# A change to a kernel

A Trainium2 kernel in Tile. Each change is traced through the code before it is run; then its result is given, and at the end why.

## The inputs

The reference program's inputs, by name, type and shape:

~~~text
x: float32 [2708, 128]
adj: float32 [2708, 2708]
L0_gnn_W: float32 [128, 128]
L1_gnn_msg_w: float32 [128, 256]
L1_gnn_msg_b: float32 [128]
L1_gnn_upd_w: float32 [128, 256]
L1_gnn_upd_b: float32 [128]
L1_gnn_ln_w: float32 [128]
L1_gnn_ln_b: float32 [128]
~~~

## The kernel

This version passes the check below.

~~~python
from contextlib import ExitStack
import numpy as np
import concourse.bass as bass
import concourse.tile as tile
from concourse import mybir
from concourse.masks import make_identity
from concourse._compat import with_exitstack
F32 = mybir.dt.float32
U32 = mybir.dt.uint32
BF16 = mybir.dt.bfloat16
I32 = mybir.dt.int32
AF = mybir.ActivationFunctionType
OP = mybir.AluOpType
AX = mybir.AxisListType
P = 128
BALL_EPS = 1e-5
MIN_NORM = 1e-15
DEN_EPS = 1e-10
LN_EPS = 1e-5
MAGIC = 1597463007.0
FAR = 6.103033
BREAKS = (11, 18)
CHUNKS = [(0, 10), (10, 17), (17, 22)]
GROUPS = [(0, 8), (8, 6), (14, 4), (18, 2), (20, 2)]
EARLY = 8
FETCH = 14
SPLIT, BITS = 10, 16
RING = 7
def group_of(b):
    if b == 0:
        return [
            [(0, 1, 8), (1, 2, 8)],
            [(2, 4, 8), (4, 6, 4), (6, 8, 4)],
            [(8, 10, 4), (10, 12, 4), (12, 14, 4), (14, 16, 4)],
            [(16, 19, 4), (19, 22, 4)],
        ]
    s = [4, 2, 2, 1] if b == 1 else [2, 1, 1, 1] if b < 9 else [1] * 4
    return [[(0, 4, s[0]), (4, 10, s[1]), (10, 16, s[2]), (16, 22, s[3])]]
TILES = [6, 6, 5, 3, 8, 7, 5, 5, 4, 4, 4, 4, 4, 3, 3, 4, 3, 3, 3, 3, 3, 3, 3, 2, 1]
LATE = [0, 0, 4, 3, 3, 3, 2, 2, 2, 2, 2, 2, 2, 1, 2, 2, 2, 2, 2, 2, 2, 2, 2, 1, 1]
SPAN = 8192.0
def lists():
    out, t, c = [], 0, 0
    for b in range(22):
        for groups in group_of(b):
            n, late = TILES[len(out)], LATE[len(out)]
            wa = 8 * sum(g[2] for g in groups if g[0] < SPLIT)
            wb = 8 * sum(g[2] for g in groups if g[0] >= SPLIT)
            wa, wb = wa + 8 * (wa > 0), wb + 8 * (wb > 0)
            out.append((b, groups, c, wa, wb, t, n, late))
            t += n
            c += wa + wb
    return out, t, c
@with_exitstack
def hyperbolic_then_message_kernel(
    ctx: ExitStack,
    tc: tile.TileContext,
    adj: bass.AP,
    adj_t: bass.AP,
    x_nm: bass.AP,
    x_t: bass.AP,
    pack: bass.AP,
    table: bass.AP,
    out: bass.AP,
):
    nc = tc.nc
    N, D = adj.shape[0], P
    assert N % 2 == 0
    NB = (N + P - 1) // P
    NP = NB * P
    rows = [min(P, N - b * P) for b in range(NB)]
    full = NB if rows[-1] == P else NB - 1
    LISTS, NT, NC = lists()
    CMAX = max(v[3] + v[4] for v in LISTS)
    NL = len(LISTS)
    TMAX = max(TILES)
    const = ctx.enter_context(tc.tile_pool(name="const", bufs=1))
    big = ctx.enter_context(tc.tile_pool(name="big", bufs=1))
    sc = ctx.enter_context(tc.tile_pool(name="sc", bufs=1))
    ps = ctx.enter_context(tc.tile_pool(name="ps", bufs=2, space=bass.MemoryType.PSUM))
    pk = const.tile([P, pack.shape[1]], F32, name="pk")
    nc.scalar.dma_start(pk, pack)
    w0_sb, wT, rowvec, o = pk[:, :D], pk[:, D : 5 * D].rearrange("p (i d) -> p i d", d=D), {}, 5 * D
    for name in ("ub", "lw", "lb", "mbr"):
        rowvec[name] = pk[:, o : o + D]
        o += D
    mb, dg = pk[:, o : o + 1], pk[:, o + 1 : o + 1 + NB]
    xT = big.tile([P, NP], F32, name="xT")
    x_sb = big.tile([P, NB, D], F32, name="x_sb")
    for q, (to, of) in enumerate(((xT, x_t), (x_sb.rearrange("p b d -> p (b d)"), x_nm))):
        for h in range(2):
            s = slice(h * NP // 2, (h + 1) * NP // 2)
            nc.sync.dma_start(to[:, s], of[:, s])
    ident = const.tile([P, P], F32, name="ident")
    make_identity(nc, ident)
    ones = const.tile([P, P], F32, name="ones")
    nc.gpsimd.memset(ones, 1.0)
    nhalf = const.tile([P, 1], F32, name="nhalf")
    nc.gpsimd.memset(nhalf, -0.5)
    ones_b = const.tile([P, P], BF16, name="ones_b")
    nc.gpsimd.memset(ones_b, 1.0)
    tri = const.tile([P, P], BF16, name="tri")
    nc.gpsimd.affine_select(
        tri, ones_b, pattern=[[1, P]], compare_op=OP.is_gt, fill=0.0, base=0, channel_multiplier=-1
    )
    loose = dict(allow_small_or_imprecise_dtypes=True)
    iota = const.tile([P, TMAX * P], F32, name="iota")
    nc.gpsimd.iota(iota, pattern=[[1, TMAX * P]], base=0, channel_multiplier=0, **loose)
    iotaN = const.tile([P, P], F32, name="iotaN")
    nc.gpsimd.tensor_scalar(iotaN, iota[:, :P], float(N), 1.0, op0=OP.mult, op1=OP.add)
    nc.gpsimd.tensor_scalar_add(iota, iota, 0.5)
    place = const.tile([P, TMAX], F32, name="place")
    nc.gpsimd.iota(place, pattern=[[P, TMAX]], base=1, channel_multiplier=1, **loose)
    nc.gpsimd.tensor_scalar(place, place, SPAN, float(BITS * P), op0=OP.mult, op1=OP.add)
    zs = []
    for i in range(2):
        z = const.tile([P, CMAX + 1], F32, name=f"z{i}")
        nc.gpsimd.iota(z[:, 0:1], pattern=[[0, 1]], base=0, channel_multiplier=1, **loose)
        nc.gpsimd.tensor_scalar(z[:, 0:1], z[:, 0:1], float(N), 1.0, op0=OP.mult, op1=OP.add)
        zs.append(z)
    key = const.tile([P, BITS], I32, name="key")
    nc.gpsimd.iota(key, pattern=[[-1, BITS]], base=127 + 23, channel_multiplier=0)
    nc.vector.tensor_scalar(key, key, 23, None, op0=OP.logical_shift_left)
    kd = const.tile([P, BITS, P], BF16, name="kd")
    nc.gpsimd.affine_select(
        kd,
        key.bitcast(F32).unsqueeze(2).to_broadcast([P, BITS, P]),
        pattern=[[0, BITS], [-1, P]],
        compare_op=OP.is_equal,
        fill=0.0,
        base=0,
        channel_multiplier=1,
    )
    mrow = const.tile([1, 4, P], BF16, name="mrow")
    nc.gpsimd.iota(mrow, pattern=[[0, 4], [-1, P]], base=P, channel_multiplier=0, **loose)
    R = big.tile([P, NT, P], F32, name="R")
    J = const.tile([P, NT], U32, name="J")
    V = const.tile([P, NT], F32, name="V")
    rid = const.tile([P, NT], F32, name="rid")
    top = const.tile([P, NC], F32, name="top")
    limit = const.tile([P, NT], F32, name="limit")
    nc.gpsimd.memset(limit, N - 1.0)
    for _, _, _, wa, wb, t0, n, late in LISTS:
        if n > late:
            nc.gpsimd.memset(limit[:, t0 : t0 + n - late], SPLIT * P - 1.0)
    deg = const.tile([P, NL, 3], F32, name="deg")
    nc.gpsimd.memset(deg, 0.0)
    oe = const.tile([P, NL, 2], F32, name="oe")
    signs = const.tile([P, NB], F32, name="signs")
    poss = const.tile([P, NL], F32, name="poss")
    cap = const.tile([P, NL], F32, name="cap")
    least = const.tile([P, NL], F32, name="least")
    for l, (_, _, _, wa, wb, _, n, late) in enumerate(LISTS):
        nc.gpsimd.memset(cap[:, l : l + 1], float(n * P))
        nc.gpsimd.memset(least[:, l : l + 1], float((n - late) * P if wa and wb else 0))
    of_block = {b: [l for l, v in enumerate(LISTS) if v[0] == b] for b in range(NB)}
    def gather(o, src, at):
        nc.gpsimd.indirect_dma_start(
            out=o, out_offset=None, in_=src, in_offset=bass.IndirectOffsetOnAxis(ap=at, axis=0)
        )
    mx = big.tile([P, NB, D], F32, name="mx")
    y = big.tile([P, NB, D + 2], F32, name="y")
    nom = big.tile([P, NB, D + 2], F32, name="nom")
    def bank(name, bufs=2):
        return ps.tile([P, 512], F32, name=name, bufs=bufs)
    def flat(t):
        return t.rearrange("p b d -> p (b d)")
    def wide(t, n):
        return t.unsqueeze(1).to_broadcast([P, n, D])
    count = [0]
    def cols(n):
        count[0] += 1
        return sc.tile([P, NB], F32, name=f"c{count[0]}")[:, :n]
    def rsqrt(v, n, pool=None):
        if pool is None:
            h, t, o = cols(n).bitcast(I32), cols(n), cols(n)
        else:
            h = pool.tile([P, n], I32, name="rh")
            t = pool.tile([P, n], F32, name="rt")
            o = pool.tile([P, n], F32, name="ro")
        nc.vector.tensor_scalar(h, v.bitcast(I32), 1, None, op0=OP.arith_shift_right)
        nc.vector.tensor_scalar(o.bitcast(I32), h, -1.0, MAGIC, op0=OP.mult, op1=OP.add)
        for _ in range(3):
            nc.vector.tensor_mul(t, o, o)
            nc.vector.scalar_tensor_tensor(t, t, -0.5, v, op0=OP.mult, op1=OP.mult)
            nc.vector.scalar_tensor_tensor(o, t, 1.5, o, op0=OP.add, op1=OP.mult)
        return o
    def root(ss, n):
        a, o = cols(n), cols(n)
        nc.vector.tensor_scalar_max(a, ss, MIN_NORM * MIN_NORM)
        q = rsqrt(a, n)
        nc.vector.tensor_mul(o, a, q)
        return o, q
    def artanh(v, n):
        z, zz, p, a, b = (cols(n) for _ in range(5))
        nc.vector.tensor_scalar_min(z, v, 1.0 - BALL_EPS)
        nc.vector.tensor_scalar(a, z, -1.0, 1.0, op0=OP.mult, op1=OP.add)
        nc.vector.reciprocal(a, a)
        nc.vector.scalar_tensor_tensor(b, z, 1.0, a, op0=OP.add, op1=OP.mult)
        nc.scalar.activation(b, b, AF.Ln)
        nc.vector.tensor_mul(zz, z, z)
        nc.vector.tensor_scalar_mul(p, zz, 1.0 / 15)
        for k in (13, 11, 9, 7, 5, 3):
            nc.vector.scalar_tensor_tensor(p, p, 1.0 / k, zz, op0=OP.add, op1=OP.mult)
        nc.vector.scalar_tensor_tensor(p, p, 1.0, z, op0=OP.add, op1=OP.mult)
        nc.vector.scalar_tensor_tensor(p, z, 0.25, p, op0=OP.is_lt, op1=OP.mult)
        nc.vector.scalar_tensor_tensor(a, z, 0.25, b, op0=OP.is_ge, op1=OP.mult)
        nc.vector.scalar_tensor_tensor(p, a, 0.5, p, op0=OP.mult, op1=OP.add)
        return p
    def touch(func, after):
        nc.scalar.activation(cols(1), after[:, 0:1], func)
    stream = ctx.enter_context(tc.tile_pool(name="stream", bufs=2))
    small = ctx.enter_context(tc.tile_pool(name="small", bufs=2))
    edge = ctx.enter_context(tc.tile_pool(name="edge", bufs=2))
    fin = ctx.enter_context(tc.tile_pool(name="fin", bufs=2))
    ss_x, ss_m = cols(NB), cols(NB)
    touch(AF.Ln, ones)
    quads = [(g, min(4, NB - g)) for g in range(0, NB, 4)]
    for g, n in quads:
        mp = bank("kx")
        for k in range(n):
            s = slice((g + k) * P, (g + k + 1) * P)
            nc.tensor.matmul(mp[:, k * P : (k + 1) * P], lhsT=xT[:, s], rhs=w0_sb, start=True, stop=True)
        setup = nc.scalar.copy(flat(mx[:, g : g + n, :]), mp[:, : n * P])
        t = small.tile([P, 4, D], F32, name="work", bufs=3)
        nc.vector.tensor_mul(t[:, :n, :], mx[:, g : g + n, :], mx[:, g : g + n, :])
        nc.vector.tensor_reduce(ss_m[:, g : g + n], t[:, :n, :], axis=AX.X, op=OP.add)
    for b in range(NB):
        t = small.tile([P, D], F32, name="junk")
        setup = nc.scalar.activation(t, x_sb[:, b, :], AF.Square, accum_out=ss_x[:, b : b + 1])
    xn, xq = root(ss_x, NB)
    ax = artanh(xn, NB)
    nc.vector.tensor_mul(ax, ax, xq)
    touch(AF.Tanh, ax)
    mxn, mxq = root(ss_m, NB)
    a, th, u, v, c = (cols(NB) for _ in range(5))
    nc.vector.tensor_mul(a, ax, mxn)
    nc.scalar.activation(u, a, AF.Exp, scale=-2.0)
    nc.scalar.activation(th, a, AF.Tanh)
    nc.vector.tensor_scalar_add(v, u, 1.0)
    nc.vector.reciprocal(v, v)
    nc.vector.tensor_mul(v, v, v)
    nc.vector.scalar_tensor_tensor(v, u, 4.0, v, op0=OP.mult, op1=OP.mult)
    nc.vector.tensor_scalar_max(v, v, BALL_EPS)
    nc.vector.reciprocal(v, v)
    nc.vector.tensor_mul(c, th, mxq)
    nc.vector.scalar_tensor_tensor(c, v, 2.0, c, op0=OP.mult, op1=OP.mult)
    nc.vector.memset(y[:, :, D + 1 : D + 2], 1.0)
    nc.vector.tensor_scalar(y[:, :, D], v, 2.0, -1.0, op0=OP.mult, op1=OP.add)
    for g, n in quads:
        nc.vector.tensor_mul(
            y[:, g : g + n, :D], mx[:, g : g + n, :], c[:, g : g + n].unsqueeze(2).to_broadcast([P, n, D])
        )
    ss, ssp = (sc.tile([P, NB], F32, name=name) for name in ("ss", "ssp"))
    products = []
    def layer0(b):
        aT = stream.tile([P, NB, P], F32, name="aT")
        nc.sync.dma_start(aT, adj_t[b])
        sgn = stream.tile([P, NB, P], BF16, name="sgn", bufs=1)
        nc.scalar.activation(sgn, aT, AF.Sign, accum_out=signs[:, b : b + 1])
        op = bank("mp", 3)
        for j in range(NB):
            if j in BREAKS:
                yield
            p = nc.tensor.matmul(
                op[:, : D + 2], lhsT=aT[:, j, :], rhs=y[:, j, :], start=(j == 0), stop=(j == NB - 1)
            )
        products.append(p)
        nc.vector.scalar_tensor_tensor(
            nom[:, b, :], y[:, b, :], dg[:, b : b + 1], op[:, : D + 2], op0=OP.mult, op1=OP.add
        )
        v, t = nom[:, b, :D], small.tile([P, D], F32, name="junk")
        nc.scalar.activation(t, v, AF.Square, accum_out=ss[:, b : b + 1])
        t = small.tile([P, D], F32, name="junk_p", bufs=1)
        nc.vector.scalar_tensor_tensor(
            t, v, 0.0, v, op0=OP.max, op1=OP.mult, accum_out=ssp[:, b : b + 1]
        )
        yield sgn
    def keys(l, sgn):
        b, groups, c0, wa, wb, *_ = LISTS[l]
        w = len(groups) * P
        kp = bank("kx")
        nc.tensor.matmul(
            kp[:, :w], lhsT=ones_b[0:1, :], rhs=mrow.rearrange("p g m -> p (g m)")[:, :w], start=True, stop=False
        )
        for i, (j0, j1, _) in enumerate(groups):
            for j in range(j0, j1):
                q = j if j0 < SPLIT else j - NB + BITS
                nc.tensor.matmul(
                    kp[:, i * P : (i + 1) * P], lhsT=sgn[:, j, :], rhs=kd[:, q, :], start=False,
                    stop=(i == len(groups) - 1 and j == j1 - 1),
                )
        c = c0 + 8 * (wa > 0)
        for i, (_, _, S) in enumerate(groups):
            seg = kp[:, i * P : (i + 1) * P].rearrange("p (m s) -> p s m", s=S)
            for s in range(S):
                nc.vector.max(top[:, c : c + 8], seg[:, s, :])
                c += 8
        t = small.tile([P, 4 * P], BF16, name="junk_s", bufs=1)
        nc.scalar.activation(t[:, :w], kp[:, :w], AF.Sign, accum_out=poss[:, l : l + 1])
    EXP = 0x7F800000
    def extract(l):
        b, groups, c0, wa, wb, t0, n, late = LISTS[l]
        C = wa + wb
        def tmp(name, dt=F32, w=CMAX):
            return small.tile([P, w], dt, name=name, bufs=2 if name in ("m", "whole") else 1)[:, :C]
        tk = top[:, c0 : c0 + C]
        u0, u1 = 8 * (wa > 0), C - 8 * (wb > 0)
        lead, rest = tmp("lead"), tmp("rest")
        nc.vector.tensor_scalar(
            lead.bitcast(I32)[:, u0:u1], tk.bitcast(I32)[:, u0:u1], EXP, None, op0=OP.bitwise_and
        )
        nc.vector.tensor_tensor(rest[:, u0:u1], tk[:, u0:u1], lead[:, u0:u1], op=OP.subtract)
        if wa:
            nc.vector.max(tk[:, 0:8], rest[:, 8:wa])
        if wb:
            nc.vector.max(tk[:, C - 8 : C], rest[:, wa : C - 8])
        m = tmp("m")
        parts = [(k, s) for k, s in ((0, slice(0, wa)), (1, slice(wa, C))) if s.stop > s.start]
        for k, s in parts:
            nc.vector.tensor_scalar(
                m[:, s], tk[:, s], 256.0, None, op0=OP.is_ge, op1=OP.add, accum_out=deg[:, l, k + 1 : k + 2]
            )
        whole = tmp("whole", I32)
        nc.scalar.copy(whole, tk)
        op = bank("sel", 1)
        db = small.tile([P, 3], BF16, name="db")
        nc.scalar.copy(db, deg[:, l, :])
        nc.tensor.matmul(op[:, 0:2], lhsT=tri, rhs=db[:, 1:3], start=True, stop=False)
        nc.tensor.matmul(op[:, 0:2], lhsT=ones_b, rhs=db[:, 0:2], start=False, stop=True)
        nc.scalar.copy(oe[:, l, :], op[:, 0:2])
        mid = small.tile([P, 2], F32, name="mid")
        nc.vector.scalar_tensor_tensor(mid, op[:, 0:2], -2.0, deg[:, l, 1:3], op0=OP.mult, op1=OP.subtract)
        for k, _ in parts:
            first = n - late if k and wa else 0
            dl = deg[:, l, k + 1 : k + 2]
            for k0 in range(first, n, 4):
                k1 = min(n, k0 + 4)
                r0 = small.tile([P, 4 * P], F32, name="work", bufs=3)[:, : (k1 - k0) * P]
                nc.scalar.activation(r0, iota[:, k0 * P : k1 * P], AF.Abs, scale=2.0, bias=mid[:, k : k + 1])
                o = flat(R[:, t0 + k0 : t0 + k1, :])
                if k and wa:
                    nc.vector.scalar_tensor_tensor(o, r0, dl, o, op0=OP.is_lt, op1=OP.add)
                else:
                    nc.vector.tensor_scalar(o, r0, dl, None, op0=OP.is_lt)
        yield
        scan, code = tmp("scan"), tmp("code")
        bits, low = tmp("bits", I32), tmp("low", I32)
        nc.vector.tensor_scalar(
            bits, tk.bitcast(I32), 16, 0x7F80, op0=OP.logical_shift_right, op1=OP.bitwise_and
        )
        nc.vector.tensor_scalar(low, whole, 255, None, op0=OP.bitwise_and)
        for k, s in parts:
            nc.vector.tensor_tensor_scan(scan[:, s], m[:, s], m[:, s], oe[:, l, k : k + 1], op0=OP.add, op1=OP.max)
            nc.vector.scalar_tensor_tensor(
                code[:, s], bits[:, s], 17281.0 + P * (NB - BITS) * k, low[:, s], op0=OP.subtract, op1=OP.add
            )
        z = zs[l % 2][:, : C + 1]
        nc.vector.scalar_tensor_tensor(z[:, 1:], scan, SPAN, code, op0=OP.mult, op1=OP.add)
        F = small.tile([P, TMAX], U32, name="F", bufs=3)
        step = 512 // (C + 1)
        for k0 in range(0, n, step):
            k1 = min(n, k0 + step)
            w = k1 - k0
            t = slice(t0 + k0, t0 + k1)
            sp = bank("sel", 1)[:, : w * (C + 1)].rearrange("p (t c) -> p t c", t=w)
            for k in range(w):
                nc.tensor.matmul(sp[:, k, :], lhsT=R[:, t0 + k0 + k, :], rhs=z, start=True, stop=True)
            dist = small.tile([P, 512], F32, name="work", bufs=3)[:, : w * C].rearrange("p (t c) -> p t c", t=w)
            nc.vector.tensor_tensor(
                dist, sp[:, :, 1:], place[:, k0:k1].unsqueeze(2).to_broadcast([P, w, C]), op=OP.subtract
            )
            nc.scalar.copy(rid[:, t], sp[:, :, 0])
            near = small.tile([P, TMAX], F32, name="near")[:, :w]
            nc.vector.tensor_reduce(near, dist, axis=AX.X, op=OP.min, apply_absolute_value=True)
            nc.vector.scalar_tensor_tensor(J[:, t], near, -1.0, limit[:, t], op0=OP.add, op1=OP.min)
            nc.vector.scalar_tensor_tensor(
                F[:, k0:k1], J[:, t], float(b * P * N - 1), rid[:, t], op0=OP.add, op1=OP.add
            )
        for t in range(t0, t0 + n):
            gather(V[:, t : t + 1], adj.rearrange("i (j o) -> (i j) o", o=1), F[:, t - t0 : t - t0 + 1])
    x1, x1T, gd = x_sb, xT, nom
    s_nm = mx
    def layer0_end(b0, b1):
        n = b1 - b0
        sb = slice(b0, b1)
        count[0] = 0
        touch(AF.Ln, ones)
        den, r = nom[:, sb, D], nom[:, sb, D + 1]
        di, t, v, e, f = (cols(n) for _ in range(5))
        nc.vector.tensor_scalar_max(di, den, DEN_EPS)
        nc.vector.tensor_scalar_min(t, den, -DEN_EPS)
        nc.vector.scalar_tensor_tensor(di, den, 0.0, di, op0=OP.is_ge, op1=OP.mult)
        nc.vector.scalar_tensor_tensor(t, den, 0.0, t, op0=OP.is_lt, op1=OP.mult)
        nc.vector.tensor_add(di, di, t)
        nc.vector.reciprocal(di, di)
        nc.vector.tensor_mul(v, di, di)
        nc.vector.tensor_mul(v, v, ss[:, sb])
        tn, tq = root(v, n)
        a = artanh(tn, n)
        touch(AF.Gelu, a)
        nc.vector.scalar_tensor_tensor(e, a, 0.5, r, op0=OP.mult, op1=OP.mult)
        nc.vector.tensor_scalar(e, e, FAR, -FAR, op0=OP.min, op1=OP.max)
        nc.vector.tensor_mul(e, e, tq)
        nc.vector.tensor_mul(e, e, di)
        w, p = cols(n), cols(n)
        nc.vector.tensor_sub(w, ss[:, sb], ssp[:, sb])
        nc.vector.scalar_tensor_tensor(p, e, 0.0, ssp[:, sb], op0=OP.is_ge, op1=OP.mult)
        nc.vector.tensor_scalar(t, e, 0.0, None, op0=OP.is_lt)
        nc.vector.scalar_tensor_tensor(w, w, 0.0, t, op0=OP.max, op1=OP.mult)
        nc.vector.tensor_add(w, w, p)
        nc.vector.tensor_mul(t, e, e)
        nc.vector.tensor_mul(w, w, t)
        un, uq = root(w, n)
        nc.scalar.activation(f, un, AF.Tanh)
        nc.vector.tensor_mul(f, f, uq)
        nc.vector.tensor_mul(f, f, e)
        yield
        st, mv = sc.tile([P, n, 6], F32, name=f"st{b0}"), sc.tile([P, n, 2], F32, name=f"mv{b0}")
        parts = [(g, min(4, b1 - g)) for g in range(b0, b1, 4)]
        for g, gn in parts:
            tm = nom[:, g : g + gn, :D]
            for k in range(gn):
                nc.scalar.activation(nom[:, g + k, :D], nom[:, g + k, :D], AF.Relu, scale=f[:, g + k - b0 : g + k - b0 + 1])
            nc.vector.tensor_add(tm, tm, x_sb[:, g : g + gn, :])
            for k in range(gn):
                nc.vector.bn_stats(st[:, g + k - b0, :], nom[:, g + k, :D])
                nc.vector.bn_aggr(mv[:, g + k - b0, :], st[:, g + k - b0, :])
        ve = cols(n)
        nc.vector.tensor_scalar_add(ve, mv[:, :, 1], LN_EPS)
        rs = rsqrt(ve, n)
        yield
        for g, gn in parts:
            tp = bank("kx")
            for k in range(gn):
                i = g + k - b0
                nc.vector.tensor_scalar(
                    x1[:, g + k, :], nom[:, g + k, :D], mv[:, i, 0:1], rs[:, i : i + 1], op0=OP.subtract, op1=OP.mult
                )
                nc.tensor.transpose(tp[:, k * P : (k + 1) * P], x1[:, g + k, :], ident)
            nc.scalar.copy(x1T[:, g * P : (g + gn) * P], tp[:, : gn * P])
            dt = edge.tile([P, 4, D], F32, name="dt", bufs=1)
            for k0 in range(0, gn, 2):
                n2 = min(2, gn - k0)
                sd = bank("X")
                for k in range(n2):
                    i = slice((g + k0 + k) * P, (g + k0 + k + 1) * P)
                    nc.tensor.matmul(
                        sd[:, 2 * k * D : 2 * (k + 1) * D], lhsT=x1T[:, i], rhs=flat(wT[:, 0:2, :]), start=True, stop=True
                    )
                sd = sd.rearrange("p (b h d) -> p h b d", h=2, d=D)[:, :, :n2, :]
                nc.scalar.copy(dt[:, k0 : k0 + n2, :], sd[:, 1])
                i = slice(g + k0, g + k0 + n2)
                nc.vector.tensor_add(s_nm[:, i, :], sd[:, 0], wide(rowvec["mbr"], n2))
            nc.sync.dma_start(
                table[g * P : (g + gn) * P, :].rearrange("(b p) d -> p b d", p=P), dt[:, :gn, :]
            )
            nc.vector.tensor_add(gd[:, g : g + gn, :D], s_nm[:, g : g + gn, :], dt[:, :gn, :])
            nc.scalar.activation(gd[:, g : g + gn, :D], gd[:, g : g + gn, :D], AF.Gelu)
            for k in range(g, g + gn):
                nc.scalar.mul(gd[:, k, :D], gd[:, k, :D], dg[:, k : k + 1])
            yield
    xlb = y
    def moments(v, st, mv, ks, k0=0):
        for k in ks:
            nc.vector.bn_stats(st[:, k - k0, :], v[:, k, :])
            nc.vector.bn_aggr(mv[:, k, :], st[:, k - k0, :])
    def inverse_root(ve, n, pool, last):
        if not last:
            return rsqrt(ve, n, pool)
        o = pool.tile([P, n], F32, name="ro")
        nc.gpsimd.tensor_tensor(o, ve, nhalf[:, 0:1].to_broadcast([P, n]), op=OP.pow)
        return o
    def update(h, k, b, ags):
        up = bank("sel", 1)
        s = slice(b * P, (b + 1) * P)
        nc.tensor.matmul(up[:, :D], lhsT=x1T[:, s], rhs=wT[:, 2, :], start=True, stop=False)
        for ag in ags:
            nc.tensor.matmul(up[:, :D], lhsT=ag, rhs=wT[:, 3, :], start=False, stop=False)
        nc.tensor.matmul(up[:, :D], lhsT=ones[0:1, :], rhs=rowvec["ub"][0:1, :], start=False, stop=True)
        nc.scalar.activation(h[:, k, :], up[:, :D], AF.Gelu)
    def finish(h, b0, n, pool, last):
        mv = mvs.pop(b0)
        ve = pool.tile([P, n], F32, name="ve1")
        nc.vector.tensor_scalar_add(ve, mv[:, :, 1], LN_EPS)
        rs = inverse_root(ve, n, pool, last)
        yield
        st = pool.tile([P, n, 6], F32, name="st1")
        mw = pool.tile([P, n, 2], F32, name="mv1")
        for k in range(n):
            v = h[:, k, :]
            nc.vector.scalar_tensor_tensor(v, v, mv[:, k, 0:1], rowvec["lw"], op0=OP.subtract, op1=OP.mult)
            nc.vector.scalar_tensor_tensor(v, v, rs[:, k : k + 1], xlb[:, b0 + k, :D], op0=OP.mult, op1=OP.add)
            moments(h, st, mw, [k])
            if k % 2 and k + 1 < n:
                yield
        ve = pool.tile([P, n], F32, name="ve1")
        nc.vector.tensor_scalar_add(ve, mw[:, :, 1], LN_EPS)
        yield
        rs = inverse_root(ve, n, pool, last)
        if not last:
            nb = pool.tile([P, n], F32, name="nb")
            nc.vector.scalar_tensor_tensor(nb, mw[:, :, 0], -1.0, rs, op0=OP.mult, op1=OP.mult)
        for k in range(n):
            v, r = h[:, k, :], rows[b0 + k]
            if last:
                nc.vector.tensor_scalar(v, v, mw[:, k, 0:1], rs[:, k : k + 1], op0=OP.subtract, op1=OP.mult)
            else:
                nc.scalar.activation(v, v, AF.Identity, scale=rs[:, k : k + 1], bias=nb[:, k : k + 1])
            nc.sync.dma_start(out[(b0 + k) * P : (b0 + k) * P + r, :], h[:r, k, :])
        yield
    mvs = {}
    def first(h, b0, n, pool, k):
        if k == 0:
            mvs[b0] = pool.tile([P, n, 2], F32, name="mv0")
        st = pool.tile([P, 1, 6], F32, name="st0")
        nc.vector.tensor_add(h[:, k, :], h[:, k, :], x1[:, b0 + k, :])
        moments(h, st, mvs[b0], [k], k)
    def node(h, k, b, b0, n, more, pool=fin):
        agT = edge.tile([P, P], F32, name="agT")
        nc.scalar.copy(agT, sums.pop(b)[:, :P])
        yield
        update(h, k, b, [agT, *more])
        yield
        first(h, b0, n, pool, k)
        if k == n - 1:
            yield
            yield from finish(h, b0, n, pool, last=(b == NB - 1))
    queue = []
    def step():
        for g in list(queue):
            if next(g, queue) is queue:
                queue.remove(g)
    def own(b, ag):
        nc.tensor.matmul(ag[:, :P], lhsT=gd[:, b, :D], rhs=ident, start=True, stop=False)
    early, late, soon = {}, {}, set()
    for b in range(NB):
        spans = [(t0, t0 + n - lt, t0 + n) for l in of_block[b] for *_, t0, n, lt in [LISTS[l]]]
        early[b] = [t for a, e, _ in spans for t in range(a, e)]
        late[b] = [t for _, e, z in spans for t in range(e, z)]
        soon.update(early[b])
    def fours(parts, before):
        v = [(b, t, t == ts[0], t == ts[-1], before) for b, ts in parts for t in ts]
        return [v[k : k + 4] for k in range(0, len(v), 4)]
    work = fours([(b, early[b]) for b in range(EARLY)], True)
    ahead = len(work)
    work += fours([(b, late[b] if b < EARLY else early[b] + late[b]) for b in range(NB)], False)
    rooms, sums, whole = [], {}, []
    done = [0]
    group = {b: (g0, gn) for g0, gn in GROUPS for b in range(g0, g0 + gn)}
    def fetch():
        if len(rooms) < (len(work) if whole else ahead):
            dd = edge.tile([P, 4, P], F32, name="dd", bufs=RING)
            for k, (_, t, *_) in enumerate(work[len(rooms)]):
                gather(dd[:, k, :], table[: SPLIT * P] if t in soon else table, J[:, t : t + 1])
            rooms.append(dd)
    def messages():
        q, ts = done[0], work[done[0]]
        done[0] += 1
        w = len(ts)
        dd = rooms[q][:, :w, :]
        X = bank("kx" if q >= ahead and q % 2 else "X").rearrange("p (t d) -> p t d", d=D)[:, :w, :]
        rv = edge.tile([P, 4, P], F32, name="rv", bufs=3)
        for k, (b, t, *_) in enumerate(ts):
            nc.tensor.matmul(X[:, k, :], lhsT=R[:, t, :], rhs=s_nm[:, b, :], start=True, stop=True)
            nc.vector.tensor_scalar(
                rv[:, k, :], iotaN, rid[:, t : t + 1], V[:, t : t + 1], op0=OP.is_equal, op1=OP.mult
            )
        nc.vector.tensor_tensor(dd, X, dd, op=OP.add)
        nc.scalar.activation(dd, dd, AF.Gelu)
        for k, (b, t, first, final, before) in enumerate(ts):
            mine = before or b >= EARLY
            if first:
                while len(sums) > 2:
                    step()
                sums[b] = bank("mp", 3)
                if mine:
                    own(b, sums[b])
            nc.tensor.matmul(
                sums[b][:, :P], lhsT=dd[:, k, :], rhs=rv[:, k, :], start=(first and not mine), stop=final
            )
            if final and before:
                nc.scalar.copy(gd[:, b, :D], sums.pop(b)[:, :P])
            elif final:
                g0, gn = group[b]
                queue.append(node(gd[:, g0 : g0 + gn, :D], b - g0, b, g0, gn, [gd[:, b, :D]] if b < EARLY else []))
        fetch()
        step()
    ends, found, placed = [], [], []
    with tc.issue_after(setup.ins):
        for b in range(NB):
            block = layer0(b)
            next(block)
            for x in placed:
                next(x, None)
            placed = []
            next(block)
            for x in found:
                next(x)
            placed, found = found, []
            sgn = next(block)
            for l in of_block[b]:
                keys(l, sgn)
                found.append(extract(l))
            if b == 0 or b == NB - 1:
                for x in found:
                    next(x)
                    next(x, None)
                for x in placed:
                    next(x, None)
                found, placed = [], []
            for e in ends:
                next(e, None)
                next(e, None)
            if b >= FETCH:
                fetch()
            for b0, b1 in CHUNKS:
                if b == b1 - 1 and b1 < NB:
                    ends.append(layer0_end(b0, b1))
                    next(ends[-1])
    for e in ends:
        for _ in e:
            pass
    for _ in layer0_end(*CHUNKS[-1]):
        with tc.issue_after(products[-1].ins):
            for _ in range(2):
                messages()
    whole.append(True)
    while len(rooms) < done[0] + RING:
        fetch()
    for g, n in quads:
        nc.vector.tensor_add(xlb[:, g : g + n, :D], x1[:, g : g + n, :], wide(rowvec["lb"], n))
    while done[0] < len(work):
        messages()
    while queue:
        step()
    bad = sc.tile([P, NL], F32, name="bad")
    nc.vector.tensor_add(bad, oe[:, :, 1], deg[:, :, 2])
    nc.vector.tensor_tensor(bad, bad, cap, op=OP.is_gt)
    low_ = sc.tile([P, NL], F32, name="low_")
    nc.vector.tensor_tensor(low_, oe[:, :, 1], least, op=OP.is_lt)
    nc.vector.tensor_add(bad, bad, low_)
    runs = []
    for _, _, c0, wa, wb, *_ in LISTS:
        if runs and runs[-1][2:4] == (wa, wb):
            runs[-1] = (*runs[-1][:4], runs[-1][4] + 1)
        else:
            runs.append((c0, 0, wa, wb, 1))
    seconds = [
        top[:, c0 : c0 + k * (wa + wb)].rearrange("p (k w) -> p k w", w=wa + wb)[:, :, s]
        for c0, _, wa, wb, k in runs
        for s in ([slice(0, 8)] if wa else []) + ([slice(wa + wb - 8, wa + wb)] if wb else [])
    ]
    bad1 = sc.tile([P, len(seconds) + 2], F32, name="bad1")
    for i, v in enumerate(seconds):
        k = v.shape[1]
        f = small.tile([P, NL, 8], F32, name="bits3")[:, :k, :]
        nc.vector.tensor_scalar(f.bitcast(I32), v.bitcast(I32), EXP, None, op0=OP.bitwise_and)
        nc.vector.tensor_tensor(f, v, f, op=OP.subtract)
        nc.vector.tensor_reduce(bad1[:, i : i + 1], f, axis=AX.XY, op=OP.max)
    nc.vector.tensor_reduce(
        bad1[:, -2:-1], top.rearrange("p (k e) -> p k e", e=8)[:, :, 7], axis=AX.X, op=OP.max
    )
    nc.vector.tensor_scalar(bad1[:, :-1], bad1[:, :-1], 256.0, None, op0=OP.is_ge)
    nc.vector.tensor_reduce(bad1[:, -1:], bad, axis=AX.X, op=OP.max)
    flags = sc.tile([P, 2], F32, name="flags")
    nc.vector.tensor_reduce(flags[:, 0:1], bad1, axis=AX.X, op=OP.max)
    nc.vector.tensor_reduce(flags[:, 1:2], poss, axis=AX.X, op=OP.add)
    nc.vector.tensor_scalar(
        flags[:, 1:2], flags[:, 1:2], float(P * sum(len(v[1]) for v in LISTS)), None, op0=OP.not_equal
    )
    cnt = sc.tile([P, 2], F32, name="cnt")
    nc.vector.tensor_reduce(cnt[:, 0:1], signs, axis=AX.X, op=OP.add)
    nc.vector.tensor_reduce(cnt[:, 1:2], deg.rearrange("p l k -> p (l k)"), axis=AX.X, op=OP.add)
    bp = bank("sel", 1)
    nc.tensor.matmul(bp[:, 0:2], lhsT=ones, rhs=flags, start=True, stop=True)
    nc.tensor.matmul(bp[:, 2:4], lhsT=ones, rhs=cnt, start=True, stop=True)
    tot = sc.tile([P, 4], F32, name="tot")
    nc.scalar.copy(tot, bp[:, 0:4])
    nc.vector.tensor_tensor(tot[:, 2:3], tot[:, 2:3], tot[:, 3:4], op=OP.not_equal)
    nc.vector.tensor_add(tot[:, 0:1], tot[:, 0:1], tot[:, 1:2])
    nc.vector.tensor_add(tot[:, 0:1], tot[:, 0:1], tot[:, 2:3])
    flag = sc.tile([P, 1], I32, name="flag")
    nc.vector.tensor_copy(flag, tot[:, 0:1])
    dense = nc.values_load(flag[0:1, 0:1], min_val=0, max_val=2 * P + 1)
    with tc.If(dense > 0):
        with tc.tile_pool(name="dn", bufs=1) as dn:
            room = R.rearrange("p t i -> p (t i)")
            dT, sT, agT, row = (room[:, k * NP : (k + 1) * NP] for k in range(4))
            ge = flat(mx)
            nc.vector.memset(agT, 0.0)
            for c0 in range(0, NP, 512):
                c1_ = min(NP, c0 + 512)
                dp = bank("mp", 3)
                nc.tensor.matmul(dp[:, : c1_ - c0], lhsT=wT[:, 1, :], rhs=x1T[:, c0:c1_], start=True, stop=True)
                nc.vector.tensor_copy(dT[:, c0:c1_], dp[:, : c1_ - c0])
                sp = bank("kx")
                nc.tensor.matmul(sp[:, : c1_ - c0], lhsT=wT[:, 0, :], rhs=x1T[:, c0:c1_], start=True, stop=True)
                nc.vector.tensor_scalar_add(sT[:, c0:c1_], sp[:, : c1_ - c0], mb)
            with tc.For_i(0, N, 1) as i:
                nc.sync.dma_start(row[:, :N], adj[bass.ds(i, 1), :].to_broadcast([P, N]))
                nc.scalar.activation(ge[:, :N], dT[:, :N], AF.Gelu, bias=sT[:, bass.ds(i, 1)])
                nc.vector.tensor_mul(ge[:, :N], ge[:, :N], row[:, :N])
                nc.vector.tensor_reduce(agT[:, bass.ds(i, 1)], ge[:, :N], axis=AX.X, op=OP.add)
            for b in range(NB):
                h = dn.tile([P, 1, D], F32, name="h")
                update(h, 0, b, [agT[:, b * P : (b + 1) * P]])
                first(h, b, 1, dn, 0)
                for _ in finish(h, b, 1, dn, last=False):
                    pass
_INS = [
    "x",
    "adj",
    "L0_gnn_W",
    "L1_gnn_msg_w",
    "L1_gnn_msg_b",
    "L1_gnn_upd_w",
    "L1_gnn_upd_b",
    "L1_gnn_ln_w",
    "L1_gnn_ln_b",
]
def by_partition(a, w):
    n = a.shape[0]
    nb = (n + P - 1) // P
    whole = np.zeros((nb * P, w), a.dtype)
    whole[:n] = a.reshape(n, w)
    return whole.reshape(nb, P, w).transpose(1, 0, 2).reshape(P, nb * w)
def layouts(x, adj, w0, msg_w, msg_b, upd_w, upd_b, ln_w, ln_b):
    n = adj.shape[0]
    nb = (n + P - 1) // P
    whole = np.zeros((nb * P, nb * P), adj.dtype)
    whole[:n, :n] = adj
    np.fill_diagonal(whole, 0.0)
    t = whole.reshape(nb, P, nb, P).transpose(0, 3, 2, 1)
    xt = np.zeros((P, nb * P), x.dtype)
    xt[:, :n] = x.T
    parts = [w0] + [w[:, h * P : (h + 1) * P].T for w in (msg_w, upd_w) for h in (0, 1)]
    parts += [np.broadcast_to(v, (P, P)) for v in (upd_b, ln_w, ln_b, msg_b)]
    parts += [msg_b.reshape(P, 1), by_partition(np.diagonal(adj), 1)]
    return {
        "adj_t": np.ascontiguousarray(t),
        "x_nm": by_partition(x, P),
        "x_t": xt,
        "pack": np.ascontiguousarray(np.concatenate(parts, axis=1)),
    }
def kernel(**inputs):
    import numpy as _np
    import concourse.bacc as _bacc
    import concourse.tile as _tile
    from concourse import mybir as _mybir
    from concourse.bass_utils import run_bass_kernel_spmd as _run
    nc = _bacc.Bacc("TRN2", target_bir_lowering=False, num_devices=1)
    arrays = {}
    def put(name, a):
        a = _np.ascontiguousarray(a)
        arrays[f"in_{name}_dram"] = a
        return nc.dram_tensor(f"in_{name}_dram", a.shape, _mybir.dt.from_np(a.dtype), kind="ExternalInput").ap()
    arrays_in = [_np.asarray(inputs[name]) for name in _INS]
    adj = put("adj", arrays_in[1])
    args = {name: put(name, a) for name, a in layouts(*arrays_in).items()}
    shape = arrays_in[0].shape
    table = nc.dram_tensor("table_dram", (-(-shape[0] // P) * P, P), F32, kind="Internal").ap()
    out = nc.dram_tensor("out_0_dram", shape, _mybir.dt.from_np(_np.dtype("float32")), kind="ExternalOutput").ap()
    with _tile.TileContext(nc) as tc:
        hyperbolic_then_message_kernel(
            tc,
            adj,
            *args.values(),
            table,
            out,
        )
    r = _run(nc, [arrays], core_ids=[0])
    return r.results[0]["out_0_dram"]
~~~

## The check

Each version is built for the chip and then run in the instruction-level simulator with its race detector on. The run must end, and the outputs must be finite and agree with the reference within bounds. A version can fail by a data race, a semaphore race, a deadlock, NaN or inf, wrong values, a read of memory that it has not written, or a refusal by the build. The simulator fills memory that was never written with NaN and refuses most reads of bytes that still belong to an earlier tile. Tile gives a tile its slot at its first write; tiles of one tag take their slots in the order in which the code first writes them, while other ready work may be reordered; a deadlock over slots is found when the kernel is built.

## Change 1, to the kernel above

~~~diff
--- before.py
+++ after.py
@@ -20,24 +20,25 @@
 MAGIC = 1597463007.0
 FAR = 6.103033
 BREAKS = (11, 18)
-CHUNKS = [(0, 10), (10, 17), (17, 22)]
+CHUNKS = [(0, 13), (13, 18), (18, 22)]
 GROUPS = [(0, 8), (8, 6), (14, 4), (18, 2), (20, 2)]
 EARLY = 8
 FETCH = 14
-SPLIT, BITS = 10, 16
+SPLIT, BITS = 13, 16
 RING = 7
 def group_of(b):
     if b == 0:
         return [
             [(0, 1, 8), (1, 2, 8)],
             [(2, 4, 8), (4, 6, 4), (6, 8, 4)],
-            [(8, 10, 4), (10, 12, 4), (12, 14, 4), (14, 16, 4)],
+            [(8, 10, 4), (10, 13, 4), (13, 14, 4), (14, 16, 4)],
             [(16, 19, 4), (19, 22, 4)],
         ]
-    s = [4, 2, 2, 1] if b == 1 else [2, 1, 1, 1] if b < 9 else [1] * 4
-    return [[(0, 4, s[0]), (4, 10, s[1]), (10, 16, s[2]), (16, 22, s[3])]]
+    if b == 1:
+        return [[(0, 4, 4), (4, 8, 2), (8, 13, 2), (13, 22, 2)]]
+    return [[(0, 4, 2 if b < 9 else 1), (4, 13, 1), (13, 22, 1)]]
 TILES = [6, 6, 5, 3, 8, 7, 5, 5, 4, 4, 4, 4, 4, 3, 3, 4, 3, 3, 3, 3, 3, 3, 3, 2, 1]
-LATE = [0, 0, 4, 3, 3, 3, 2, 2, 2, 2, 2, 2, 2, 1, 2, 2, 2, 2, 2, 2, 2, 2, 2, 1, 1]
+LATE = [0, 0, 2, 3, 3, 3, 2, 2, 2, 2, 2, 2, 2, 1, 1, 2, 1, 1, 2, 2, 2, 2, 2, 1, 1]
 SPAN = 8192.0
 def lists():
     out, t, c = [], 0, 0
@@ -171,8 +172,11 @@
     def cols(n):
         count[0] += 1
         return sc.tile([P, NB], F32, name=f"c{count[0]}")[:, :n]
-    def rsqrt(v, n, pool=None):
-        if pool is None:
+    def rsqrt(v, n, pool=None, two=False):
+        if two:
+            h, t, o = (sc.tile([P, 2, NB], F32, name=f"two{k}")[:, :, :n] for k in range(3))
+            h = h.bitcast(I32)
+        elif pool is None:
             h, t, o = cols(n).bitcast(I32), cols(n), cols(n)
         else:
             h = pool.tile([P, n], I32, name="rh")
@@ -251,7 +255,8 @@
         nc.vector.tensor_mul(
             y[:, g : g + n, :D], mx[:, g : g + n, :], c[:, g : g + n].unsqueeze(2).to_broadcast([P, n, D])
         )
-    ss, ssp = (sc.tile([P, NB], F32, name=name) for name in ("ss", "ssp"))
+    both = sc.tile([P, 2, NB], F32, name="both")
+    ss, sp = both[:, 0], both[:, 1]
     products = []
     def layer0(b):
         aT = stream.tile([P, NB, P], F32, name="aT")
@@ -273,7 +278,7 @@
         nc.scalar.activation(t, v, AF.Square, accum_out=ss[:, b : b + 1])
         t = small.tile([P, D], F32, name="junk_p", bufs=1)
         nc.vector.scalar_tensor_tensor(
-            t, v, 0.0, v, op0=OP.max, op1=OP.mult, accum_out=ssp[:, b : b + 1]
+            t, v, 0.0, v, op0=OP.max, op1=OP.mult, accum_out=sp[:, b : b + 1]
         )
         yield sgn
     def keys(l, sgn):
@@ -387,34 +392,31 @@
         count[0] = 0
         touch(AF.Ln, ones)
         den, r = nom[:, sb, D], nom[:, sb, D + 1]
-        di, t, v, e, f = (cols(n) for _ in range(5))
-        nc.vector.tensor_scalar_max(di, den, DEN_EPS)
-        nc.vector.tensor_scalar_min(t, den, -DEN_EPS)
-        nc.vector.scalar_tensor_tensor(di, den, 0.0, di, op0=OP.is_ge, op1=OP.mult)
-        nc.vector.scalar_tensor_tensor(t, den, 0.0, t, op0=OP.is_lt, op1=OP.mult)
-        nc.vector.tensor_add(di, di, t)
+        di, sr, w, p, neg, sg, e, f = (cols(n) for _ in range(8))
+        nc.vector.tensor_scalar(di, den, DEN_EPS, None, op0=OP.abs_max)
         nc.vector.reciprocal(di, di)
-        nc.vector.tensor_mul(v, di, di)
-        nc.vector.tensor_mul(v, v, ss[:, sb])
-        tn, tq = root(v, n)
-        a = artanh(tn, n)
-        touch(AF.Gelu, a)
-        nc.vector.scalar_tensor_tensor(e, a, 0.5, r, op0=OP.mult, op1=OP.mult)
+        nc.vector.tensor_scalar(sr, den, 0.0, 0.5, op0=OP.is_ge, op1=OP.subtract)
+        nc.vector.tensor_mul(sr, sr, r)
+        nc.vector.tensor_sub(w, ss[:, sb], sp[:, sb])
+        nc.vector.scalar_tensor_tensor(p, sr, 0.0, sp[:, sb], op0=OP.is_ge, op1=OP.mult)
+        nc.vector.tensor_scalar(neg, sr, 0.0, None, op0=OP.is_lt)
+        nc.vector.scalar_tensor_tensor(w, w, 0.0, neg, op0=OP.max, op1=OP.mult)
+        nc.vector.tensor_add(sp[:, sb], w, p)
+        nc.vector.tensor_scalar(sg, neg, -2.0, 1.0, op0=OP.mult, op1=OP.add)
+        a = sc.tile([P, 2, NB], F32, name="norms")[:, :, :n]
+        nc.vector.tensor_scalar_max(a, both[:, :, sb], MIN_NORM * MIN_NORM)
+        q = rsqrt(a, n, two=True)
+        nc.vector.tensor_mul(a, a, q)
+        nc.vector.tensor_mul(sg, sg, q[:, 1])
+        nc.vector.tensor_mul(f, a[:, 0], di)
+        t = artanh(f, n)
+        touch(AF.Gelu, t)
+        nc.vector.tensor_mul(e, t, sr)
         nc.vector.tensor_scalar(e, e, FAR, -FAR, op0=OP.min, op1=OP.max)
-        nc.vector.tensor_mul(e, e, tq)
-        nc.vector.tensor_mul(e, e, di)
-        w, p = cols(n), cols(n)
-        nc.vector.tensor_sub(w, ss[:, sb], ssp[:, sb])
-        nc.vector.scalar_tensor_tensor(p, e, 0.0, ssp[:, sb], op0=OP.is_ge, op1=OP.mult)
-        nc.vector.tensor_scalar(t, e, 0.0, None, op0=OP.is_lt)
-        nc.vector.scalar_tensor_tensor(w, w, 0.0, t, op0=OP.max, op1=OP.mult)
-        nc.vector.tensor_add(w, w, p)
-        nc.vector.tensor_mul(t, e, e)
-        nc.vector.tensor_mul(w, w, t)
-        un, uq = root(w, n)
-        nc.scalar.activation(f, un, AF.Tanh)
-        nc.vector.tensor_mul(f, f, uq)
-        nc.vector.tensor_mul(f, f, e)
+        nc.vector.tensor_mul(e, e, q[:, 0])
+        nc.vector.scalar_tensor_tensor(w, e, 0.0, a[:, 1], op0=OP.abs_max, op1=OP.mult)
+        nc.scalar.activation(f, w, AF.Tanh)
+        nc.vector.tensor_mul(f, f, sg)
         yield
         st, mv = sc.tile([P, n, 6], F32, name=f"st{b0}"), sc.tile([P, n, 2], F32, name=f"mv{b0}")
         parts = [(g, min(4, b1 - g)) for g in range(b0, b1, 4)]
~~~

### Trace

1. The diff, hunk by hunk.
- `CHUNKS` becomes (0,13),(13,18),(18,22) and `SPLIT` 13. This touches `limit`, `table[: SPLIT * P]` and the order of `layer0_end` yields.
- `group_of` gets new column groups, so `wa`, `wb`, `top`, `tk` widths and `kp` columns change. `LATE` changes at lists 2, 14, 16 and 17.
- `rsqrt` gets `two=True`, with tags `two0..two2`, shape [P,2,NB].
- `ss`, `ssp` become views of one tile `both`, named `ss`, `sp`. `layer0` accumulates into `sp`.
- The head of `layer0_end` is rewritten: new tile `norms`, ops `abs_max`, signs in `sr`, `neg`, `sg`.

2. Widths. List 0: 8·16+8 = 136. List 1: 8·(8+4+4)+8 = 136. List 2: groups starting at 8 and 10 are low, so wa = 72, and 13 and 14 are high, so wb = 72; C = 144, the same CMAX as before (40+104). b=1: wa = 8·8+8 = 72, wb = 24. b=2..8: wa = 32, wb = 16. b≥9: wa = 24, wb = 16. For the last ones `nc.vector.max(tk[:, C - 8 : C], rest[:, wa : C - 8])` reads exactly 8 elements, enough for eight maxima. `z` is [P,145]; `step = 512 // 145` = 3 uses 435 columns, and C = 40 gives step 12, 492 columns. One bank holds each.

3. Key exponents. Low groups take q = j up to 12; the high ones take `j - NB + BITS` = j−6, that is 7..15. Both fit the 16 rows of `kd`. The smallest weight is 2^(23−15) = 256, above `mrow`'s 128, and the largest is 2^23 with integer parts: 24 bits, exact. Group (4,13) spans 2^19..2^11 and is exact too.

4. Decoding. `bits` is 128·(150−q), so `code` = 2047 − (128j + m) with the 768 offset for k=1, independent of SPLIT. Can an empty slot with the same scan value win? In the low part its code is at most −1, so |dist| ≥ 2049, against a real maximum of 13·128 = 1664. In the high part the extra 768 gives 2817 against 2816. Real entries win in both.

5. Do the flags still cover overflow? `bad1` tests every eighth maximum and the residue of seconds; `least` tests `(n - late) * P`, which for list 2 is now 384 low edges. A miss raises `dense`, which recomputes the second layer in the `tc.If`. That costs time rather than correctness. `poss` uses `len(v[1])`, so three groups are counted right. `runs` merges lists of equal (wa, wb), at most 13 long, within NL.

6. Order of yields. Chunk 0 has parts (0,4),(4,4),(8,4),(12,1). At b=12 its head runs. At b=13 two `next` calls run the statistics and part 0. At b=14 they run parts 4 and 8. Then `if b >= FETCH: fetch()` runs at b=14, before part (12,1), which writes rows 1536..1663 at b=15. Previously (0,10) was finished at b=11. So the first gather from `table[: SPLIT * P]` precedes, in code order, the write of its last 128 rows.

7. Does that gather use those rows? The first fetch takes `work[0]`: tiles 0..3 of block 0, list 0, whose groups are blocks 0 and 1. Real `J` values are below 256, written by part 0. Only unused places clamp to `limit` = 1663. `TILES[0]` is 6, so places run to 768 and tiles 0..3 are the first 512; they hold padding only if list 0 has fewer than 512 edges. The adjacency is not printed. A six-tile allotment suggests 641 to 768 edges. The second fetch, at b=15, comes after part (12,1). The later table write overlaps the earlier read's declared region, and Tile records that as write-after-read, so it is ordered, without a cycle: the gather needs only parts already traced.

8. Could fetches now deadlock on `dd`? Fetches run at b=14..21, eight, with RING 7, unchanged. Early tile count goes from 34 to 36, so `ahead` is 9 in both. The last chunk (18,22) yields three times, giving 6 messages instead of 8; those use rooms 0..5. Afterwards `len(rooms) < done[0] + RING` fetches up to 13, and 13−6 = 7 fits the ring. All later gathers follow the last chunk's table writes.

9. Chunk 1 (13,18): head at b=17, statistics and part 13 at b=18, part 17 at b=19. Chunk 0 ended at b=15, so the reset `count[0] = 0` does not let two live chunks share the `c` tags. `norms` and `two*` are read only within one head, so bufs=1 frees them for the next chunk.

10. Name `sp`. `extract` assigns its own local `sp`. The outer body assigns `sp = bank("kx")` in the dense branch, after every `layer0` and `layer0_end` call. Therefore `layer0` and `layer0_end` see the `both` view. No remaining line names `ssp`.

11. New arithmetic. `di` = 1/max(|den|, 1e-10). `sr` = ±0.5·r holds the sign. `sp` becomes the positive or negative share, as the old test on `e` chose, since artanh is nonnegative. `f` = sqrt(ss)·di equals the old `tn`. `e·q[:,0]` equals the old e·tq·di, with the clamp at the same point. `w` = |e|·sqrt(share); tanh(w)·`sg`, where `sg` carries `q[:,1]`, equals the old tanh·uq·e. Padding rows: den = 0, r = 0, ss = 0 give a = 1e-15, di = 1e10, f = 1e-5, e = 0, f = 0: finite. In `rsqrt`, o·o near 1e30 stays in fp32.

12. Operands. All are in SBUF, starting at partition 0. The 3-D views [P,2,n] match among `a`, `h`, `t`, `o`. `both[:, :, sb]` is written by `accum_out` for b < b1 before the head is traced. The Trainium skill does not list `abs_max`; it is a plain ALU name used like `max`.

13. Weighing. No certain fault was found. The riskiest new access is the b=14 gather over rows not yet written; `(0, 1, 8), (1, 2, 8)` in list 0 confines its real indices to the first 256 rows, provided its first four tiles are full. A NaN through padding, or a simulator check over the whole source region, is the residual risk. A pass is expected.

Verdict before the run: it passes the check (chance of passing: 79 in 100).

### Result

The version deadlocked.

~~~text
DeadlockException: Deadlock detected!
Tile ve1_5131 (needed by I-5132, InstTensorScalarPtr from kernel.py::487) is waiting for a slot of tag 've1' (without tag= or offset=, a tile's tag is its name) of pool 'fin' (bufs=2); all of that tag's slots are held by ve1_5117, ve1_5129.
If the tiles on a line above must be live at the same time, raise bufs= for their tag or give some of them another tag.
  line 766, in kernel: with _tile.TileContext(nc) as tc:
~~~

## Trying a fix

Pool `fin` has two `ve1` slots, held by ve1_5117 and ve1_5129 when ve1_5131 needs one. `finish` keeps its second `ve` across a yield. `LATE[2]` going from 4 to 2 leaves 63 tiles instead of 65 after the early ones. The finals of blocks 17, 19 and 21 then fall in the last three messages, 13, 14 and 15 of that part; before, in 13, 15 and 16. Three steps after the last message, groups 14 and 18 each write their second `ve` and group 20 its first. The slot-freeing `rsqrt` calls come in the next step, and their `rh` and `rt` tiles queue behind group 18's second `ve` users; group 20's turn comes first in code. Three slots are needed, at both `ve1` calls; changing `LATE` or `GROUPS` would only move the coincidence.

~~~diff
--- before.py
+++ after.py
@@ -484,5 +484,5 @@
     def finish(h, b0, n, pool, last):
         mv = mvs.pop(b0)
-        ve = pool.tile([P, n], F32, name="ve1")
+        ve = pool.tile([P, n], F32, name="ve1", bufs=3)
         nc.vector.tensor_scalar_add(ve, mv[:, :, 1], LN_EPS)
         rs = inverse_root(ve, n, pool, last)
@@ -497,5 +497,5 @@
             if k % 2 and k + 1 < n:
                 yield
-        ve = pool.tile([P, n], F32, name="ve1")
+        ve = pool.tile([P, n], F32, name="ve1", bufs=3)
         nc.vector.tensor_scalar_add(ve, mw[:, :, 1], LN_EPS)
         yield
~~~

At most three `ve1` tiles are live in code order, so three slots suffice. `ro`, `mv1` and `st1` stay within two; a third `mv0` can wait for group 14's traced-later reads, as it already could in the passing version. The added space is a few bytes per partition. The remaining risk lies in what the build stop hid: the new norm arithmetic and the gather at b=14 before rows 1536 to 1663 are written. A pass is likelier than not. Chance of passing: 77 in 100.

The patched version was refused by the build.

~~~text
DOES NOT COMPILE: (TensorScalarPtr: I-2238)Source Kernel "kernel:"File "kernel.py",line 396 [INTERNAL_ERROR] [NCC_IXCG864] ISA check failed
 6# 0x00005619F86B059B in bin/walrus_driver
[cut]
~~~

### A second try, on top of the first

The first try's fault is gone: the slot deadlock no longer appears, and the compiler back end now reports a fault it hid. The ISA check NCC_IXCG864 fails on I-2238, a TensorScalarPtr at line 396. The last hunk's new side starts at 392 with `count[0] = 0`; counting on, 396 is the change's `tensor_scalar(di, den, DEN_EPS, None, op0=OP.abs_max)`, and the first patch added no lines. The trace took `abs_max` for a plain name used like `max`. The message names no field and is cut; the operator is the likely cause, since the kernel has passed with `tensor_scalar` on other operators. `w` is likely refused alike. Both need an absolute value from usual operators: the larger of -v and v, then the floor at `DEN_EPS` or the product with `a[:, 1]`.

~~~diff
--- before.py
+++ after.py
@@ -394,5 +394,6 @@
         den, r = nom[:, sb, D], nom[:, sb, D + 1]
         di, sr, w, p, neg, sg, e, f = (cols(n) for _ in range(8))
-        nc.vector.tensor_scalar(di, den, DEN_EPS, None, op0=OP.abs_max)
+        nc.vector.scalar_tensor_tensor(di, den, -1.0, den, op0=OP.mult, op1=OP.max)
+        nc.vector.tensor_scalar_max(di, di, DEN_EPS)
         nc.vector.reciprocal(di, di)
         nc.vector.tensor_scalar(sr, den, 0.0, 0.5, op0=OP.is_ge, op1=OP.subtract)
@@ -415,5 +416,6 @@
         nc.vector.tensor_scalar(e, e, FAR, -FAR, op0=OP.min, op1=OP.max)
         nc.vector.tensor_mul(e, e, q[:, 0])
-        nc.vector.scalar_tensor_tensor(w, e, 0.0, a[:, 1], op0=OP.abs_max, op1=OP.mult)
+        nc.vector.scalar_tensor_tensor(w, e, -1.0, e, op0=OP.mult, op1=OP.max)
+        nc.vector.tensor_mul(w, w, a[:, 1])
         nc.scalar.activation(f, w, AF.Tanh)
         nc.vector.tensor_mul(f, f, sg)
~~~

No `abs_max` remains, and the new lines use only `mult` and `max`. Negation is exact, so `di` and `w` keep their intended values, and no tile is added. The cut message may hide a refusal of another new line, such as `is_ge` followed by `subtract`. The simulator has judged neither the new arithmetic nor the gather at b=14. These risks are smaller than the evidence for a pass. Chance of passing: 83 in 100.

The patched version passed the check.

The version with both tries passed the check, though the patched version was not run on a chip. It cures the slot fault and removes `abs_max`, the operator of the refused line. The first try's "their `rh` and `rt` tiles queue behind group 18's second `ve` users" is false: group 14's `rsqrt` comes first there, and group 20 writes neither tag. The shared tag is `ro`. The first try's "changing `LATE` or `GROUPS` would only move the coincidence" is too strong: with `LATE[2]` back at 4 the three finals fall in messages 13, 15 and 16 again, for which two slots were enough. No run tested the edit to `w` alone.

## Why change 1 failed

The deciding rule is the slot rule that the check states: a tag's tiles are first written in code order. By the code, `ro` closes the circle, though the message names only `ve1`. Group (20,2) is `last`, so `inverse_root` writes only `ro` for it, by `pow`, from its first `ve1`. That `ro` comes in code before the one that group (14,4) needs to finish reading its second `ve1`. Neither can go first with two `ve1` slots. With three, group (20,2) gets its slot and the order resolves, a cure for this schedule.

Before the change, the final of block 19 came two messages after that of block 17, with block 21's one message later, and this spacing protected these lines. Group (14,4) read its second `ve1` before (18,2) wrote its own.

The second fault lies in an instruction's form, most likely its operator: each instruction must also pass the compiler back end's ISA check, which comes after ordering. A name in `AluOpType` does not show that the instruction takes it.

On a chip. The build stops while the instructions are being ordered, so no program exists and nothing reaches a chip.

The trace in hindsight. Step 8 went wrong. It asked only "Could fetches now deadlock on `dd`?" and saw "`ahead` is 9 in both", but never recounted the work after `ahead`, 65 tiles against 63. No step visited `queue`, `node`, `finish` or pool `fin`, so the edit to `LATE` was judged only by its effect on `least` (step 5) and on the early tile count (step 8).

Dividing the last tile indices of blocks 17, 19 and 21 by four, then walking `finish` for n=4 and n=2 through each `step()`, would have shown the three tiles.

Step 12 met the second fault and let it go: it called `abs_max` "a plain ALU name used like `max`", although no line of the passing kernel uses it. The patched version forms the absolute value from `mult` and `max`, and the refusal is gone. The b=14 gather, which step 13 called the riskiest access, passed the check.

To carry over. When a change alters the tile counts that feed a batched work list, recompute in which batch each group ends. Then count, per tag, the tiles that overlapping generators hold across a `yield`, together with the one that the next generator writes meanwhile, against `bufs`. A count above `bufs` is not yet a deadlock, as `mv0` shows: it is one when the release of every tile that holds a slot must itself wait, here through the order of another tag, for the tile that wants the slot. Treat an operator that no passing line uses as unproven until the build accepts it.
